# Pacing the first expert-row loads on the sync queue against the node-sum gathers

A Trainium2 kernel in raw Bass, reviewed for correctness before it was run.

## The reference

~~~python
import numpy as np
import jax
import jax.numpy as jnp
def _softmax(x, axis=-1):
    return jax.nn.softmax(x, axis=axis)
def _gelu(x):
    return jax.nn.gelu(x, approximate=True)
def _silu(x):
    return jax.nn.silu(x)
def _sigmoid(x):
    return jax.nn.sigmoid(x)
def _layernorm(x, axis=-1, eps=1e-05):
    m = jnp.mean(x, axis=axis, keepdims=True)
    v = jnp.var(x, axis=axis, keepdims=True)
    return (x - m) / jnp.sqrt(v + eps)
def _scatter_add(tgt, idx, src, axis=0):
    return tgt.at[idx].add(src)
def _segment_sum(src, seg, n):
    return jax.ops.segment_sum(src, seg, n)
kernel_name = 'mk_gnn_ffn_d1_gnn_r32_936020'
def setup_inputs(seed: int=0):
    np.random.seed(seed)
    _w = jnp.asarray
    def _rec_inputs():
        import jax
        import jax.numpy as jnp
        _gk = jax.random.key(seed)
        x = -0.0002117 + 1 * jax.random.normal(jax.random.fold_in(_gk, 1), (3125, 256), jnp.float32)
        _s = jax.random.randint(jax.random.fold_in(_gk, 2), (25000,), 0, 3125, jnp.int32)
        _d = jax.random.randint(jax.random.fold_in(_gk, 3), (25000,), 0, 3125, jnp.int32)
        _loop = jnp.arange(3125, dtype=jnp.int32)
        src = jnp.concatenate([_s, _d, _loop])
        dst = jnp.concatenate([_d, _s, _loop])
        _o = jnp.argsort(dst, stable=True)
        src = src[_o]
        dst = dst[_o]
        edge_weight = jax.random.uniform(jax.random.fold_in(_gk, 12), (53125,), jnp.float32, 0.0, 1)
        return (x, src, dst, edge_weight)
    x, src, dst, edge_weight = _rec_inputs()
    def _L0_gnn_setup():
        import jax, jax.numpy as jnp
        import numpy as np
        N_NODES = 3125
        N_EDGES = 100000
        IN_C = 256
        OUT_C = 256
        key = jax.random.key(seed)
        k1, k2, k3, k4, k5 = jax.random.split(key, 5)
        limit = float(np.sqrt(6.0 / (IN_C + OUT_C)))
        W = jax.random.uniform(k2, (IN_C, OUT_C), jnp.float32, -limit, limit)
        return {'x': jax.random.normal(k1, (N_NODES, IN_C), jnp.float32), 'W': W, 'bias': jnp.zeros((OUT_C,), jnp.float32), 'edge_row': jax.random.randint(k3, (N_EDGES,), 0, N_NODES, jnp.int32), 'edge_col': jax.random.randint(k4, (N_EDGES,), 0, N_NODES, jnp.int32), 'edge_val': jax.random.uniform(k5, (N_EDGES,), jnp.float32)}
    _L0_gnn_all = _L0_gnn_setup()
    _L0_gnn_in = {k: v for k, v in _L0_gnn_all.items() if k in ('W', 'bias')}
    del _L0_gnn_all
    def _L0_ffn_setup():
        import jax, jax.numpy as jnp
        import numpy as np
        B, N, D = (16, 128, 256)
        NUM_EXPERTS, TOP_K, HEADS = (4, 2, 4)
        N_EDGES = 32768
        LN_EPS = 1e-05
        def _layernorm(x, g, b):
            mu = x.mean(-1, keepdims=True)
            var = ((x - mu) ** 2).mean(-1, keepdims=True)
            return (x - mu) * jax.lax.rsqrt(var + LN_EPS) * g + b
        def _forward(x, edge_index, W_gat, att_src, att_dst, b_gat, ln_gamma, ln_beta, W1, b1, W2, b2):
            Bc, Nc, Dc = x.shape
            M = Bc * Nc
            x_flat = x.reshape(M, Dc)
            h = (x_flat @ W_gat).reshape(M, HEADS, NUM_EXPERTS)
            loops = jnp.arange(M, dtype=edge_index.dtype)
            src = jnp.concatenate([edge_index[0], loops])
            dst = jnp.concatenate([edge_index[1], loops])
            a_src = (h * att_src).sum(-1)
            a_dst = (h * att_dst).sum(-1)
            e = jax.nn.leaky_relu(a_src[src] + a_dst[dst], negative_slope=0.2)
            e_max = jax.ops.segment_max(e, dst, num_segments=M)
            ee = jnp.exp(e - e_max[dst])
            denom = jax.ops.segment_sum(ee, dst, num_segments=M)
            alpha = ee / (denom[dst] + 1e-16)
            msg = h[src] * alpha[:, :, None]
            agg = jax.ops.segment_sum(msg, dst, num_segments=M).reshape(M, HEADS * NUM_EXPERTS) + b_gat
            scores = _layernorm(agg, ln_gamma, ln_beta).reshape(M, HEADS, NUM_EXPERTS).mean(1)
            scores = scores.reshape(Bc, Nc, NUM_EXPERTS)
            topk_s, topk_i = jax.lax.top_k(scores, TOP_K)
            w = jax.nn.softmax(topk_s, axis=-1)
            out = jnp.zeros_like(x)
            for ei in range(NUM_EXPERTS):
                g = jnp.where(topk_i == ei, w, 0.0).sum(-1)
                hh = jax.nn.gelu(x @ W1[ei] + b1[ei], approximate=False)
                out = out + g[..., None] * (hh @ W2[ei] + b2[ei])
            return out
        key = jax.random.key(seed)
        ks = jax.random.split(key, 8)
        s = 0.05
        return {'x': jax.random.normal(ks[0], (B, N, D), jnp.float32), 'W_gat': jax.random.normal(ks[1], (D, HEADS * NUM_EXPERTS), jnp.float32) * s, 'att_src': jax.random.normal(ks[2], (HEADS, NUM_EXPERTS), jnp.float32) * s, 'att_dst': jax.random.normal(ks[3], (HEADS, NUM_EXPERTS), jnp.float32) * s, 'b_gat': jnp.zeros((HEADS * NUM_EXPERTS,), jnp.float32), 'ln_gamma': jnp.ones((HEADS * NUM_EXPERTS,), jnp.float32), 'ln_beta': jnp.zeros((HEADS * NUM_EXPERTS,), jnp.float32), 'W1': jax.random.normal(ks[4], (NUM_EXPERTS, D, 2 * D), jnp.float32) * s, 'b1': jnp.zeros((NUM_EXPERTS, 2 * D), jnp.float32), 'W2': jax.random.normal(ks[5], (NUM_EXPERTS, 2 * D, D), jnp.float32) * s, 'b2': jnp.zeros((NUM_EXPERTS, D), jnp.float32), 'edge_index': jax.random.randint(ks[6], (2, N_EDGES), 0, B * N, jnp.int32)}
    _L0_ffn_all = _L0_ffn_setup()
    _L0_ffn_in = {k: v for k, v in _L0_ffn_all.items() if k in ('W_gat', 'att_src', 'att_dst', 'b_gat', 'ln_gamma', 'ln_beta', 'W1', 'b1', 'W2', 'b2', 'edge_index')}
    del _L0_ffn_all
    return {'x': x, 'src': src, 'dst': dst, 'edge_weight': edge_weight, 'L0_gnn_W': _L0_gnn_in['W'], 'L0_gnn_bias': _L0_gnn_in['bias'], 'L0_ffn_W_gat': _L0_ffn_in['W_gat'], 'L0_ffn_att_src': _L0_ffn_in['att_src'], 'L0_ffn_att_dst': _L0_ffn_in['att_dst'], 'L0_ffn_b_gat': _L0_ffn_in['b_gat'], 'L0_ffn_ln_gamma': _L0_ffn_in['ln_gamma'], 'L0_ffn_ln_beta': _L0_ffn_in['ln_beta'], 'L0_ffn_W1': _L0_ffn_in['W1'], 'L0_ffn_b1': _L0_ffn_in['b1'], 'L0_ffn_W2': _L0_ffn_in['W2'], 'L0_ffn_b2': _L0_ffn_in['b2'], 'L0_ffn_edge_index': _L0_ffn_in['edge_index']}
def reference(x, src, dst, edge_weight, L0_gnn_W, L0_gnn_bias, L0_ffn_W_gat, L0_ffn_att_src, L0_ffn_att_dst, L0_ffn_b_gat, L0_ffn_ln_gamma, L0_ffn_ln_beta, L0_ffn_W1, L0_ffn_b1, L0_ffn_W2, L0_ffn_b2, L0_ffn_edge_index):
    import jax
    import jax.numpy as jnp
    def _L0_gnn_ref(x, W, bias, edge_row, edge_col, edge_val):
        import jax, jax.numpy as jnp
        import numpy as np
        N_NODES = 3125
        N_EDGES = 100000
        IN_C = 256
        OUT_C = 256
        h = x @ W
        msgs = h[edge_col] * edge_val[:, None]
        agg = jax.ops.segment_sum(msgs, edge_row, num_segments=N_NODES)
        return agg + bias
    def _L0_ffn_ref(x, W_gat, att_src, att_dst, b_gat, ln_gamma, ln_beta, W1, b1, W2, b2, edge_index):
        import jax, jax.numpy as jnp
        import numpy as np
        B, N, D = (16, 128, 256)
        NUM_EXPERTS, TOP_K, HEADS = (4, 2, 4)
        N_EDGES = 32768
        LN_EPS = 1e-05
        def _layernorm(x, g, b):
            mu = x.mean(-1, keepdims=True)
            var = ((x - mu) ** 2).mean(-1, keepdims=True)
            return (x - mu) * jax.lax.rsqrt(var + LN_EPS) * g + b
        def _forward(x, edge_index, W_gat, att_src, att_dst, b_gat, ln_gamma, ln_beta, W1, b1, W2, b2):
            Bc, Nc, Dc = x.shape
            M = Bc * Nc
            x_flat = x.reshape(M, Dc)
            h = (x_flat @ W_gat).reshape(M, HEADS, NUM_EXPERTS)
            loops = jnp.arange(M, dtype=edge_index.dtype)
            src = jnp.concatenate([edge_index[0], loops])
            dst = jnp.concatenate([edge_index[1], loops])
            a_src = (h * att_src).sum(-1)
            a_dst = (h * att_dst).sum(-1)
            e = jax.nn.leaky_relu(a_src[src] + a_dst[dst], negative_slope=0.2)
            e_max = jax.ops.segment_max(e, dst, num_segments=M)
            ee = jnp.exp(e - e_max[dst])
            denom = jax.ops.segment_sum(ee, dst, num_segments=M)
            alpha = ee / (denom[dst] + 1e-16)
            msg = h[src] * alpha[:, :, None]
            agg = jax.ops.segment_sum(msg, dst, num_segments=M).reshape(M, HEADS * NUM_EXPERTS) + b_gat
            scores = _layernorm(agg, ln_gamma, ln_beta).reshape(M, HEADS, NUM_EXPERTS).mean(1)
            scores = scores.reshape(Bc, Nc, NUM_EXPERTS)
            topk_s, topk_i = jax.lax.top_k(scores, TOP_K)
            w = jax.nn.softmax(topk_s, axis=-1)
            out = jnp.zeros_like(x)
            for ei in range(NUM_EXPERTS):
                g = jnp.where(topk_i == ei, w, 0.0).sum(-1)
                hh = jax.nn.gelu(x @ W1[ei] + b1[ei], approximate=False)
                out = out + g[..., None] * (hh @ W2[ei] + b2[ei])
            return out
        return _forward(x, edge_index, W_gat, att_src, att_dst, b_gat, ln_gamma, ln_beta, W1, b1, W2, b2)
    x = x + _L0_gnn_ref(_layernorm(x, axis=-1), L0_gnn_W, L0_gnn_bias, src, dst, edge_weight)
    x = x + _L0_ffn_ref(_layernorm(x, axis=-1)[None], L0_ffn_W_gat, L0_ffn_att_src, L0_ffn_att_dst, L0_ffn_b_gat, L0_ffn_ln_gamma, L0_ffn_ln_beta, L0_ffn_W1, L0_ffn_b1, L0_ffn_W2, L0_ffn_b2, L0_ffn_edge_index)[0]
    return x
_drawn_inputs = setup_inputs
def setup_inputs(seed=0):
    import zlib
    import numpy as np
    out = dict(_drawn_inputs(seed))
    spreads = {'L0_gnn_bias': (0.0, 0.1),
     'L0_ffn_b_gat': (0.0, 0.1),
     'L0_ffn_ln_gamma': (1.0, 0.2),
     'L0_ffn_ln_beta': (0.0, 0.1),
     'L0_ffn_b1': (0.0, 0.388),
     'L0_ffn_b2': (0.0, 0.294)}
    factors = {'L0_ffn_att_src': 3.552, 'L0_ffn_att_dst': 4.674}
    for name, (base, spread) in spreads.items():
        noise = np.random.default_rng([zlib.crc32(name.encode()), seed]).standard_normal(out[name].shape)
        drawn = base * np.exp(spread * noise) if base else spread * noise
        out[name] = jnp.asarray(drawn.astype(out[name].dtype))
    for name, factor in factors.items():
        out[name] = (out[name] * factor).astype(out[name].dtype)
    return out
~~~

## The kernel before

This version passed the check below.

Parts that the change does not touch are left out, as marked.

~~~python
import concourse.bass as bass
from concourse import mybir
from contextlib import ExitStack
P = 128
class Steps:
    def __init__(self, engine, sem):
        self.engine, self.sem, self.value, self.offset = engine, sem, 0, 0
    def mark(self, instruction):
        self.value += 1
        instruction.then_inc(self.sem, 1)
    def wait(self):
        self.engine.wait_ge(self.sem, self.value + self.offset)
    def wait_but_last(self):
        self.engine.wait_ge(self.sem, self.value + self.offset - 1)
    def done(self, instruction):
        self.mark(instruction)
        self.wait()
    def enter(self, index, per_turn):
        self.begun, self.per_turn, self.offset = self.value, per_turn, index * per_turn
    def leave(self, turns):
        assert self.value == self.begun + self.per_turn, self.value - self.begun
        self.value, self.offset = self.begun + turns * self.per_turn, 0
def gnn_moe_kernel(nc, x, src, dst, edge_weight, W, bias, W_gat, att_src, att_dst, b_gat,
                   ln_gamma, ln_beta, W1, b1, W2, b2, edge_index, out):
    F32, I32, F16, BF16 = mybir.dt.float32, mybir.dt.int32, mybir.dt.float16, mybir.dt.bfloat16
    ALU, ACT, AX = mybir.AluOpType, mybir.ActivationFunctionType, mybir.AxisListType.X
    ds = bass.ds
    N, D = x.shape
    KD = D // P
    NT = -(-N // P)
    N_LAST = N - (NT - 1) * P
    NP_ = NT * P
    E1 = src.shape[0]
    HALF = 13
    POOL_LANES = 9
    G = 2 * HALF
    NG = -(-E1 // (P * G))
    C1 = NG * G
    E1_LAST = E1 - (P - 1) * C1
    U = 8
    K1 = -(-((P * C1 + (P - 1) * NT) // P) // U) * U
    L = -(-(P * G + 2 * (P - 1) * NT) // P // 2) * 2
    EX, _, HID = W1.shape
    KH = HID // P
    HEADS = att_src.shape[0]
    CH = HEADS * EX
    ROW = CH + 2 * HEADS
# ... lines 48 to 53 left out
    CG = -(-C2T // NG)
    SUB = 4
    SUBS = U2 // SUB
    LOOPS = -(-NT // U2)
    COUNT_TURNS = 3
    RANK_0 = COUNT_TURNS
    PLACE_TURN = RANK_0 + T2
    MOVE_0 = PLACE_TURN + 1
    MARK_0 = MOVE_0 + T2
    SLOTS = 6
    C2G = -(-C2 // SLOTS) * SLOTS
    NS = CH + HEADS
# ... lines 66 to 69 left out
    LN_EPS = 1e-5
    BIG = 1e30
    MIDDLE = float(NP_ // 2)
    NO_CHUNK = 4096.0
    GROUPS4 = -(-NT // 4)
    BLK = 512
    TB = BLK // P
    NBLK = NT // TB
    assert NT == NBLK * TB + 1 and NP_ // 2 <= 2048
    ctx = ExitStack()
    with ctx:
        def sb(name, shape, dt=F32):
            return ctx.enter_context(nc.sbuf_tensor(name, shape, dt))
        def sem(name):
            return ctx.enter_context(nc.semaphore(name))
        h_dram = nc.dram_tensor("h_rows", [NP_, D], F32, kind="Internal").ap()
        gat_dram = nc.dram_tensor("gat_rows", [NP_, ROW], F32, kind="Internal").ap()
        sums_dram = nc.dram_tensor("gat_sums", [P * C2, ROW], F32, kind="Internal").ap()
        rows_dram = nc.dram_tensor("gat_key_rows", [C2T, 2, P], F16, kind="Internal").ap()
        y_dram = nc.dram_tensor("expert_rows", [NP_, EX, D], F32, kind="Internal").ap()
# ... lines 90 to 95 left out
        REGION = max(4 * K1 + 9 * C1, (4 * HEADS + 3) * C2)
# ... lines 97 to 127 left out
        CT, n_ = part(big_w, n_, [C2T, NT], BF16)
        TK = C2T // 3
        key_rows, _ = part(big_w, n_, [3, 2 * P], F16)
        key_rows = key_rows.rearrange("p b (v e) -> p b v e", v=2)[0:TK, :, :, :]
        h_ff, _ = part(big_h, 0, [2, KH, BLK])
        olane1, _ = part(big_h, 0, [2, HALF, P])
        GT, _ = part(big_g, 0, [C2G, ROW])
        ochunk, n_ = part(big_g, 0, [2, HALF, L])
        pay_oh, n_ = part(big_g, n_, [2, HALF, 2 * L])
        PT, _ = part(big_g, 0, [C2T + 1, NT])
        y_sb, _ = part(big_y, 0, [2, TB * D])
        y_sb = y_sb.rearrange("p s (t d) -> p s t d", d=D)
        h_out, _ = part(big_y, 0, [T5, D])
        olT = (olT0, part(big_y, 0, [U2, P])[0])
        idx_s, n_ = part(region, 0, [K1], I32)
        w_s, n_ = part(region, n_, [K1])
        loc_s, n_ = part(region, n_, [K1])
        pack_i, n_ = part(region, n_, [K1], I32)
        n_sorting = n_
        lane1, n_ = part(region, n_, [C1])
        chunk1, n_ = part(region, n_, [C1])
        payload, n_ = part(region, n_, [2, C1])
        n_ranked = n_
        dst1, n_ = part(region, n_, [C1], I32)
        tile1, n_ = part(region, n_, [C1])
        n_tiled = n_
        src1, n_ = part(region, n_, [C1], I32)
        place1, n_ = part(region, n_, [C1])
        tmp1, n_ = part(region, n_, [C1], I32)
        lo2, n_ = part(region, n_ranked, [C2T])
        hi2, n_ = part(region, n_, [C2T])
        assert n_ <= n_tiled
        val2, n_ = part(region, n_, [C2T + LOOPS * U2])
        ol1, n_ = part(region, n_, [CG, P], BF16)
        pos2, n_ = part(region, n_sorting, [C2T])
        lane2, n_ = part(region, n_, [C2T + LOOPS * U2])
        col2, n_ = part(region, n_, [C2T + LOOPS * U2])
        tmp2, n_ = part(region, n_, [C2T])
        tmp2i, n_ = part(region, n_, [C2T], I32)
        SCANS = 4 * HEADS
        sums_part, _ = part(region, 0, [SCANS, C2])
        ad_e, n_ = part(region, 0, [HEADS, C2])
        e_e, n_ = part(region, n_, [HEADS, C2])
        f_e, n_ = part(region, n_, [HEADS, C2])
        s_e, n_ = part(region, n_, [HEADS, C2])
        keep, n_ = part(region, n_, [C2])
        drop_f, n_ = part(region, n_, [C2])
        drop_r, n_ = part(region, n_, [C2])
        ident = sb("ident", [P, P])
        tri = sb("tri", [P, P])
        ones = sb("ones", [P, P])
        iota16 = sb("iota16", [P, 512], F16)
        iota_k = sb("iota_k", [P, K1])
        iota_p = sb("iota_p", [P, 1])
        first_g, _ = part(big_h, 0, [NT, NG])
        bias_b = sb("bias_b", [P, D])
        w_sb = sb("w_sb", [P, KD, D])
        wgat_sb = sb("wgat_sb", [P, KD, CH])
        att_b = sb("att_b", [P, 2, CH])
        gam_b = sb("gam_b", [P, 3, CH])
        b1_sb = sb("b1_sb", [P, EX, KH])
        b2_sb = sb("b2_sb", [EX, D])
        mv = sb("mv", [P, NT, 2])
        rstd = sb("rstd", [P, 4, NT])
        eps_c = sb("eps_c", [P, 1])
        xn = sb("xn", [P, T5, D])
        xnT = sb("xnT", [P, T5, KD, P])
        bucket = sb("bucket", [P, 6, NT])
        bucket_i = sb("bucket_i", [P, NT], I32)
        global_chunk = sb("global_chunk", [P, 3, NG])
        ogc = sb("ogc", [L, 2, K1])
        keyc2 = sb("keyc2", [P, C2T])
        rank2 = sb("rank2", [P, C2T])
        stats, _ = part(rank2, 0, [NT, 6])
        tri16 = sb("tri16", [P, P], F16)
        lane_now = sb("lane_now", [P, POOL_LANES])
        group_sb = sb("group_sb", [P, 2, L])
        group_T = sb("group_T", [L, 2, P])
        zero_row = sb("zero_row", [1, K1])
        end_col = sb("end_col", [NT, 1])
        geq = ogc[0:NT, 0, :]
        tile_of_chunk = sb("tile_of_chunk", [1, K1], I32)
        idx_turn = sb("idx_turn", [P, 2, U], I32)
        big_m = sb("big_m", [P, U * (D + P)])
        msgs, n_ = part(big_m, 0, [U, D])
        S1, _ = part(big_m, n_, [U, P])
        cnt = [part(big_m, i * NT * NG, [NT, NG])[0] for i in range(6)]
        cnt_i, _ = part(big_m, 6 * NT * NG, [NT, NG], I32)
        by_g = [part(big_g, i * NT * NG, [NG, NT])[0] for i in range(3)]
        key2 = sb("key2", [P, C2], I32)
        src2 = sb("src2", [P, C2], I32)
        endpos = sb("endpos", [P, NT], I32)
        starts = sb("starts", [P, C2])
        src_sorted = sb("src_sorted", [P, C2G], I32)
        gat_slot = sb("gat_slot", [P, SLOTS, ROW])
        edge_cols = sb("edge_cols", [P, 2, NS])
        across = sb("across", [NS, 3, P + 1])
        carry = sb("carry", [P, 2, NS])
        flag_any = sb("flag_any", [P, 4])
        key_tile, _ = part(starts, 0, [C2], I32)
        node_sums, n_ = part(big_m, 0, [NT, ROW])
        agg, n_ = part(big_m, n_, [NT, CH])
        agg2, n_ = part(big_m, n_, [NT, CH])
        sc4 = sb("sc4", [P, EX, NT])
        gate = sb("gate", [P, EX, NT])
        rank4 = sb("rank4", [P, EX, NT])
        pair = bucket
        gT, n_ = part(big_g, 0, [NT, P])
        gT = gT[0:EX, :, :]
        diag, n_ = part(big_g, n_, [8, P])
        y_in = [part(place, i * EX * D, [EX, D])[0] for place, slots in ((big_h, 4), (big_w, 8), (big_t, 6)) for i in range(slots)]
        YS = len(y_in)
        bank = [ctx.enter_context(nc.psum_tensor(f"bank{i}", [P, 512], F32)) for i in range(8)]
        AGG = 4
        def agg_bank(u):
            return bank[(0, 1, 4, 5)[u % AGG]][:, 0:D]
        names = """ld_src ld_dst ld_wt ld_x ld_w ld_keys ld_ffw pads_set consts dve_step pool_step
            counts_ready counts_mm ends_ready ends_mm geq_ready geq_mm
            var_a std_a xn_ready_a xn_T_a xnT_copied_a proj_mm_a proj_taken_a
            var_b std_b xn_ready_b xn_T_b xnT_copied_b proj_mm_b proj_taken_b xT_done
            hots_ready hots_used group_copied group_T_mm group_T_copied ogc_ready moved_mm
            edges_ready onehot_ready slots_free idx_copied idx_read agg_free
            in_ready place_added bias_added ranks_done lane_hots_ready keys_ready tile_hots_ready squares_ready ol_ready cnt_mm cnt_copied tot2_ready base2_mm places_ready
            keys_T keys_T_copied key_rows_sent olT_squares olT_ready ranked r_mm r_used
            lanes_ready lane_squares lane_hots perm_ready perm_scaled perm_used perm_mm perm_taken
            table_ready table_sent gat_free gat_idx_copied gat_idx_read
            up_mm up_free down_mm down_taken y_ready
            cols_ready cols_T across_ready across_T carried exp_in exp_out
            sums_ready sums_sent var_c std_c wexp_in wexp_out
            gate_ready gate_T gate_T_copied diag_ready gb_mm gb_used out_ready out_sent""".split()
        S = {n: sem(n) for n in names}
        h_sent = [sem(f"h_sent{u}") for u in range(T5)]
        gathered = [sem(f"gathered{u}") for u in range(U)]
        gat_in = [sem(f"gat_in{u}") for u in range(SLOTS)]
        y_stored = [sem(f"y_stored{s}") for s in range(2)]
        rows_landed = [sem(f"rows_landed{s}") for s in range(2)]
        y_loaded = [sem(f"y_loaded{s}") for s in range(YS)]
        sums_in = sem("sums_in")
        block = ctx.enter_context(nc.Block())
        @block.sync
        def _(sp):
            sp.wait_ge(S["pads_set"], 1)
            for place, array, landed in ((src1, src, "ld_src"), (dst1, dst, "ld_dst"),
                                         (payload[:, 0, :], edge_weight, "ld_wt")):
                sp.dma_start(place[0:P - 1, :], array[0:(P - 1) * C1].rearrange("(p c) -> p c", c=C1)).then_inc(S[landed], 16)
                sp.dma_start(place[P - 1:P, 0:E1_LAST], array[(P - 1) * C1:E1].rearrange("(p c) -> p c", p=1)).then_inc(S[landed], 16)
            sp.dma_start(xs[:, 0:NT - 1, :], x[0:(NT - 1) * P, :].rearrange("(t p) d -> p t d", p=P)).then_inc(S["ld_x"], 16)
            sp.dma_start(xs[0:N_LAST, NT - 1, :], x[(NT - 1) * P:N, :]).then_inc(S["ld_x"], 16)
            sp.dma_start(w_sb[:, :, :], W.rearrange("(k p) n -> p k n", p=P)).then_inc(S["ld_w"], 16)
            sp.dma_start(wgat_sb[:, :, :], W_gat.rearrange("(k p) n -> p k n", p=P)).then_inc(S["ld_w"], 16)
            sp.dma_start(bias_b[:, :], bias.unsqueeze(0).to_broadcast([P, D])).then_inc(S["ld_w"], 16)
            for i, v in enumerate((att_src, att_dst)):
                sp.dma_start(att_b[:, i, :], v.rearrange("h e -> (h e)").unsqueeze(0).to_broadcast([P, CH])).then_inc(S["ld_w"], 16)
            for i, v in enumerate((ln_gamma, ln_beta, b_gat)):
                sp.dma_start(gam_b[:, i, :], v.unsqueeze(0).to_broadcast([P, CH])).then_inc(S["ld_w"], 16)
            with nc.allow_non_contiguous_dma(reason="2048 bias words, once"):
                for e in range(EX):
                    sp.dma_start(b1_sb[:, e, :], b1[e, :].rearrange("(j p) -> p j", p=P)).then_inc(S["ld_w"], 16)
            sp.dma_start(b2_sb[:, :], b2).then_inc(S["ld_w"], 16)
            sp.dma_start(key2[:, NT:C2], edge_index[1, :].rearrange("(p c) -> p c", c=C2E)).then_inc(S["ld_keys"], 16)
            sp.dma_start(src2[:, NT:C2], edge_index[0, :].rearrange("(p c) -> p c", c=C2E)).then_inc(S["ld_keys"], 16)
            with sp.Fori(0, NT // T5) as i:
                for u in range(T5):
                    sp.wait_ge(S["proj_taken_a"], 2 + i * T5 + (u + 1))
                    sp.dma_start(h_dram[ds((i * T5 + u) * P, P), :], h_out[:, u, :]).then_inc(h_sent[u], 16)
            sp.wait_ge(S["keys_T_copied"], 6)
            sp.dma_start(rows_dram.rearrange("(b c) v e -> c b v e", b=3), key_rows[:, :, :, :]).then_inc(S["key_rows_sent"], 16)
            sp.wait_ge(S["key_rows_sent"], 16)
            sp.wait_ge(S["moved_mm"], 2 + NG)
            def load_rows(k, side):
                sp.dma_start(rows2[:, side, :, :, :], rows_dram[ds(k * U2, U2), :, :].unsqueeze(0).to_broadcast([P, U2, 2, P])
                             ).then_inc(rows_landed[side], 16)
            for side in range(2):
                load_rows(side, side)
            with sp.Fori(1, T2 // 2) as i:
                for side in range(2):
                    sp.wait_ge(S["ranked"], i * 2 + side - 1)
                    sp.wait_ge(S["olT_ready"], i * 2 + side - 1)
                    load_rows(i * 2 + side, side)
            sp.wait_ge(S["perm_taken"], 1)
            for e in range(EX):
                sp.dma_start(W1_sb[:, :, e, :], W1[e, :, :].rearrange("(k p) n -> p k n", p=P)).then_inc(S["ld_ffw"], 16)
                sp.dma_start(W2_sb[:, e, :, :], W2[e, :, :].rearrange("(k p) n -> p k n", p=P)).then_inc(S["ld_ffw"], 16)
            sp.wait_ge(S["table_ready"], 1)
            sp.dma_start(gat_dram.rearrange("(t p) r -> p t r", p=P), GT[:, 0:NT, :]).then_inc(S["table_sent"], 16)
            def store_y(tile0, tiles, e, nth):
                sp.wait_ge(S["y_ready"], nth)
                sp.dma_start(y_dram[ds(tile0 * P, tiles * P), e, :].rearrange("(t p) d -> p t d", p=P),
                             y_sb[:, e % 2, 0:tiles, :]).then_inc(y_stored[e % 2], 16)
            with sp.Fori(0, NBLK) as i:
                for e in range(EX):
                    store_y(i * TB, TB, e, i * EX + (e + 1))
            for e in range(EX):
                store_y(NBLK * TB, 1, e, NBLK * EX + e + 1)
            for s in range(2):
                sp.wait_ge(y_stored[s], 16 * (EX // 2) * (NBLK + 1))
            sp.wait_ge(S["down_mm"], 2 * TB + EX * (NBLK * TB + 1))
            def load_y(t):
                sp.dma_start(y_in[t % YS], y_dram[t * P:(t + 1) * P, :, :]).then_inc(y_loaded[t % YS], 16)
            for t in range(YS):
                load_y(t)
            for t in range(NT):
                sp.wait_ge(S["out_ready"], t + 1)
                rows = P if t < NT - 1 else N_LAST
                sp.dma_start(out[t * P:t * P + rows, :], xs[0:rows, t, :]).then_inc(S["out_sent"], 16)
                if t + YS < NT:
                    load_y(t + YS)
            sp.wait_ge(S["out_sent"], 16 * NT)
        @block.gpsimd
        def _(pool):
            steps = Steps(pool, S["pool_step"])
            steps.mark(pool.memset(xs[:, NT - 1, :], 0.0))
            for v in (src1, dst1, payload[:, 0, :]):
                steps.mark(pool.memset(v, 0))
            steps.wait()
            pool.nop().then_inc(S["pads_set"], 1)
            steps.mark(pool.memset(ident[:, :], 0.0))
            steps.mark(pool.memset(ones[:, :], 1.0))
            steps.mark(pool.memset(tri[:, :], 1.0))
            steps.mark(pool.memset(first_g[:, :, :], 1.0))
            steps.mark(pool.memset(zero_row[:, :], 0.0))
            steps.mark(pool.memset(eps_c[:, :], LN_EPS))
            for v, pattern, cm in ((iota16[:, :], [[1, 512]], 0), (iota_k[:, :], [[1, K1]], 0), (iota_p[:, :], [[0, 1]], 1)):
                steps.mark(pool.iota(v, pattern=pattern, base=0, channel_multiplier=cm, allow_small_or_imprecise_dtypes=True))
            steps.wait()
            steps.mark(pool.memset(first_g[:, :, 0:1], 0.0))
            steps.mark(pool.affine_select(out=ident[:, :], in_=ident[:, :], compare_op=ALU.not_equal, fill=1.0, base=0,
                                          pattern=[[-1, P]], channel_multiplier=1))
            steps.mark(pool.affine_select(out=tri[:, :], in_=tri[:, :], compare_op=ALU.is_gt, fill=0.0, base=0,
                                          pattern=[[1, P]], channel_multiplier=-1))
            steps.mark(pool.iota(key2[:, 0:NT], pattern=[[P, NT]], base=0, channel_multiplier=1))
            steps.mark(pool.iota(src2[:, 0:NT], pattern=[[P, NT]], base=0, channel_multiplier=1))
            steps.wait()
            steps.done(pool.memset(tri16[:, :], 1.0))
            steps.done(pool.affine_select(out=tri16[:, :], in_=tri16[:, :], compare_op=ALU.is_gt, fill=0.0, base=0,
                                          pattern=[[-1, P]], channel_multiplier=1))
            pool.nop().then_inc(S["consts"], 1)
            pool.wait_ge(S["xn_ready_a"], NT)
            pool.wait_ge(S["ld_w"], 16 * (8 + EX + 1))
            pool.tensor_tensor(xs[:, :, :], xs[:, :, :], bias_b[:, :].unsqueeze(1).to_broadcast([P, NT, D]), ALU.add).then_inc(S["bias_added"], 1)
            steps.done(pool.memset(place1, 0.0))
            pool.nop().then_inc(S["place_added"], T5)
            with pool.Fori(0, NT // T5) as i:
                for u in range(T5):
                    pool.wait_ge(S["in_ready"], 1 + i * T5 + (u + 1))
                    pool.wait_ge(S["place_added"], T5 + i * T5 + u)
                    pool.nop(nofuse=True)
                    pool.tensor_tensor(place1, place1, in5[:, u, :], ALU.add).then_inc(S["place_added"], 1)
            pool.wait_ge(S["ranks_done"], 1)
            with pool.Fori(0, NG) as g:
                pool.wait_ge(S["hots_used"], g * 2 + 1)
                steps.enter(g, 1)
                steps.done(pool.tensor_copy(lane_now[:, :], lane1[:, ds(g * G, POOL_LANES)]))
                steps.leave(NG)
                pool.nop(nofuse=True)
                for c in range(POOL_LANES):
                    last = pool.tensor_scalar(olane1[:, 0, c, :], iota_k[:, 0:P], lane_now[:, c:c + 1], None, ALU.is_equal)
                last.then_inc(S["lane_hots_ready"], 1)
            pool.wait_ge(S["ld_keys"], 32)
            steps.done(pool.memset(val2, 0.0))
            steps.mark(pool.tensor_scalar(val2[:, 0:C2], src2[:, :], MIDDLE, None, ALU.subtract))
            steps.mark(pool.memset(val2[:, C2T:C2T + NT], 1.0))
            steps.wait()
            pool.wait_ge(S["edges_ready"], 1)
            for u in range(T5):
                pool.wait_ge(h_sent[u], 16 * (NT // T5))
            def gather_turn(turn, side, slots, rows, numbers, table, free, copied, landed):
                pool.tensor_copy(idx_turn[:, side, 0:slots], numbers[:, ds(turn * slots, slots)]).then_inc(copied, 1)
                pool.wait_ge(copied, turn + 1)
                for u in range(slots):
                    pool.wait_ge(free, turn * slots + (u + 1))
                    pool.nop(nofuse=True)
                    pool.indirect_dma_start(rows[:, u, :], None, table,
                                            bass.IndirectOffsetOnAxis(ap=idx_turn[:, side, u:u + 1], axis=0)).then_inc(landed[u], 16)
            def gather_all(turns, *how):
                with pool.Fori(0, turns // 2) as i:
                    gather_turn(i * 2, 0, *how)
                    gather_turn(i * 2 + 1, 1, *how)
                for turn in range(turns // 2 * 2, turns):
                    gather_turn(turn, 0, *how)
            gather_all(K1 // U, U, msgs, idx_s, h_dram, S["slots_free"], S["idx_copied"], gathered)
            pool.wait_ge(S["slots_free"], U + K1)
            pool.wait_ge(S["perm_taken"], 1)
            pool.wait_ge(S["table_sent"], 16)
            gather_all(C2G // SLOTS, SLOTS, gat_slot, src_sorted, gat_dram, S["gat_free"], S["gat_idx_copied"], gat_in)
            pool.wait_ge(S["sums_ready"], 1)
            pool.dma_start(sums_dram.rearrange("(p c) r -> p (c r)", p=P), GT[:, 0:C2, :].rearrange("p c r -> p (c r)")).then_inc(S["sums_sent"], 16)
            pool.wait_ge(S["sums_sent"], 16)
            for t in range(NT):
                pool.indirect_dma_start(node_sums[:, t, :], None, sums_dram,
                                        bass.IndirectOffsetOnAxis(ap=endpos[:, t:t + 1], axis=0)).then_inc(sums_in, 16)
        def ln_act(act, which):
            out_rows = (lambda i, u: h_out[:, u, :]) if which == "a" else (lambda i, u: GT[:, ds(i * T5 + u, 1), 0:CH])
            def copy(i, u):
                act.wait_ge(S[f"xn_T_{which}"], T5 + i * T5 + (u + 1))
                act.wait_ge(S[f"proj_mm_{which}"], i * T5 + (u + 1))
                if which == "b":
                    act.wait_ge(S["xT_done"], i * T5 + (u + 1))
                view = bank[u][:, 0:D].rearrange("p (k n) -> p k n", k=KD)
                nc.scalar.activation(xnT[:, u, :, :], view, ACT.Copy).then_inc(S[f"xnT_copied_{which}"], 1)
            def take(i, u, first):
                act.wait_ge(S[f"proj_mm_{which}"], T5 + i * T5 + (u + 1))
                if which == "a" and not first:
                    act.wait_ge(h_sent[u], i * 16)
                width = D if which == "a" else CH
                nc.scalar.activation(out_rows(i, u), bank[5 + u % 3][:, 0:width], ACT.Copy).then_inc(S[f"proj_taken_{which}"], 1)
            def turn(i, first=False):
                for u in range(T5 + 1):
                    if u < T5:
                        copy(i, u)
                    if u:
                        take(i, u - 1, first)
            turn(0, True)
            with act.Fori(1, NT // T5) as i:
                turn(i)
        @block.scalar
        def _(act):
            act.nop().then_inc(S["xnT_copied_a"], T5)
            act.nop().then_inc(S["xnT_copied_b"], T5)
            act.nop().then_inc(S["proj_taken_a"], 2)
            act.nop().then_inc(S["proj_taken_b"], 2)
            act.nop().then_inc(S["group_copied"], 2)
            act.nop().then_inc(S["cnt_copied"], 1)
            act.nop().then_inc(S["perm_scaled"], 1)
            act.nop().then_inc(S["up_free"], KH)
            act.nop().then_inc(S["down_taken"], TB)
            act.wait_ge(S["var_a"], 1)
            nc.scalar.activation(rstd[:, 1, :], rstd[:, 0, :], ACT.Sqrt).then_inc(S["std_a"], 1)
            ln_act(act, "a")
            for n in range(6):
                act.wait_ge(S["keys_T"], n + 1)
                nc.scalar.activation(key_rows[:, n // 2, n % 2, :], bank[n][0:TK, 0:P], ACT.Copy).then_inc(S["keys_T_copied"], 1)
            act.wait_ge(S["keys_ready"], 1)
            act.wait_ge(S["ranks_done"], 1)
            def group_leaves(g, side):
                act.wait_ge(S["hots_used"], g * 2 + 4)
                act.wait_ge(S["group_T_mm"], g + 1)
                nc.scalar.activation(group_sb[:, :, :], bank[3 + side][:, 0:2 * L].rearrange("p (v l) -> p v l", v=2),
                                     ACT.Copy).then_inc(S["group_copied"], 1)
            def counts_leave(g):
                act.wait_ge(S["cnt_mm"], g + 2)
                nc.scalar.activation(CT[:, ds(g * CG, CG), :], bank[0][:, 0:CG * NT].rearrange("p (u t) -> p u t", u=CG),
                                     ACT.Copy).then_inc(S["cnt_copied"], 1)
            def group_T_leaves(g):
                act.wait_ge(S["group_T_mm"], g + 2)
                act.wait_ge(S["moved_mm"], g + 2)
                nc.scalar.activation(group_T[:, :, :], bank[5][0:L, 0:2 * P].rearrange("p (v l) -> p v l", v=2),
                                     ACT.Copy).then_inc(S["group_T_copied"], 1)
            def squares(g):
                for u in range(CG):
                    last = nc.scalar.activation(ol1[:, u, :], iota16[:, 0:P], ACT.Square, scale=-1.0, bias=lo2[:, ds(g * CG + u, 1)])
                last.then_inc(S["squares_ready"], 1)
            def sort_turn(g, side, first=False):
                if not first:
                    group_leaves(g - 1, 1 - side)
                    counts_leave(g - 1)
                squares(g)
                if not first:
                    group_T_leaves(g - 1)
                act.wait_ge(S["squares_ready"], g + 1)
                nc.scalar.activation(ol1, ol1, ACT.Relu, scale=-2.0, bias=ones[:, 0:1]).then_inc(S["ol_ready"], 1)
            sort_turn(0, 0, True)
            sort_turn(1, 1)
            with act.Fori(1, NG // 2) as i:
                for side in range(2):
                    sort_turn(i * 2 + side, side)
            group_leaves(NG - 1, 1)
            counts_leave(NG - 1)
            group_T_leaves(NG - 1)
            act.wait_ge(S["cnt_copied"], NG + 1)
            for t in range(NT):
                last = nc.scalar.activation(PT[:, 1:C2T + 1, t], CT[:, :, t], ACT.Copy, accum_out=bucket[:, 0, t:t + 1])
            last.then_inc(S["tot2_ready"], 1)
            def row_hots(i, side, first):
                k = i * 2 + side
                act.wait_ge(rows_landed[side], i * 16 + 16)
                if not first:
                    act.wait_ge(S["r_mm"], k - 1)
                nc.scalar.activation(olT[side], rows2[:, side, :, 0, :], ACT.Square, scale=-1.0, bias=iota_p[:, 0:1]).then_inc(S["olT_squares"], 1)
                act.wait_ge(S["olT_squares"], k + 1)
                nc.scalar.activation(olT[side], olT[side], ACT.Relu, scale=-2.0, bias=ones[:, 0:1]).then_inc(S["olT_ready"], 1)
            for u in range(T5):
                act.wait_ge(h_sent[u], 16 * (NT // T5))
            for side in range(2):
                row_hots(0, side, True)
            with act.Fori(1, T2 // 2) as i:
                for side in range(2):
                    row_hots(i, side, False)
            act.wait_ge(S["lanes_ready"], 1)
            with act.Fori(0, T2 + LOOPS) as i:
                act.wait_ge(S["perm_scaled"], i * SUBS + 1)
                for u in range(U2):
                    last = nc.scalar.activation(olane2[:, u, :], iota16[:, 0:P], ACT.Square, scale=-1.0, bias=lane2[:, ds(i * U2 + u, 1)])
                last.then_inc(S["lane_squares"], 1)
                act.wait_ge(S["lane_squares"], i + 1)
                nc.scalar.activation(olane2, olane2, ACT.Relu, scale=-2.0, bias=ones[:, 0:1]).then_inc(S["lane_hots"], 1)
                act.wait_ge(S["lane_hots"], i + 1)
                for q in range(SUBS):
                    act.wait_ge(S["perm_used"], i * SUBS + (q + 1))
                    for u in range(q * SUB, (q + 1) * SUB):
                        last = nc.scalar.activation(oval2[:, u, :], olane2[:, u, :], ACT.Copy, scale=val2[:, ds(i * U2 + u, 1)])
# ... lines 529 to 572 left out
            for j in range(GROUPS4):
                tiles = min(4, NT - j * 4)
                act.wait_ge(S["gate_T"], j + 1)
                nc.scalar.activation(gT[:, 4 * j:4 * j + tiles, :],
# ... lines 577 to 607 left out
        def _(pe):
# ... lines 609 to 778 left out
            for j in range(GROUPS4 + 1):
                if j < GROUPS4:
                    if j >= 2:
                        pe.wait_ge(S["gate_T_copied"], j - 1)
                    for t in range(4 * j, min(4 * j + 4, NT)):
                        last = nc.tensor.transpose(bank[2 + j % 2][0:EX, (t % 4) * P:(t % 4 + 1) * P], gate[:, :, t], ident[:, :])
                    last.then_inc(S["gate_T"], 1)
                if j == 0:
                    continue
                pe.wait_ge(S["gate_T_copied"], j)
                for t in range(4 * j - 4, min(4 * j, NT)):
                    if t >= 4:
                        pe.wait_ge(S["gb_used"], t - 3)
                    rows = bank[(0, 1, 4, 5)[t % 4]][:, 0:D]
                    nc.tensor.matmul(rows, gT[:, t, :], b2_sb[:, :], start=True, stop=False)
                    pe.wait_ge(S["diag_ready"], t + 1)
                    pe.wait_ge(y_loaded[t % YS], 16 * (t // YS + 1))
                    for e in range(2):
                        last = nc.tensor.matmul(rows, diag[:, t % 4 * 2 + e, :], y_in[t % YS][:, EX - 2 + e, :], start=False, stop=(e == 1))
                    last.then_inc(S["gb_mm"], 1)
        @block.vector
        def _(dve):
            steps = Steps(dve, S["dve_step"])
            V = nc.vector
# ... lines 803 to 917 left out
            dve.wait_ge(S["geq_mm"], 1)
            steps.done(V.tensor_scalar(tile_of_chunk[:, :], bank[3][0:1, 0:K1], float(NT - 1), None, ALU.min))
            with dve.Fori(0, NT // T5) as i:
                steps.enter(i, T5)
# ... lines 922 to 1022 left out
            def rank_turn(i, side):
# ... lines 1024 to 1026 left out
                for u in range(U):
                    sum_chunk(k + RANK_0, tiles, u)
                    for c in range(2 * u, min(2 * u + 2, U2)):
                        last = V.scalar_tensor_tensor(same[:, c, :], rows2[:, side, c, 1, :], keyc2[:, ds(k * U2 + c, 1)], tri16[:, :],
                                                      ALU.is_equal, ALU.mult, accum_out=rank2[:, ds(k * U2 + c, 1)])
# ... lines 1032 to 1165 left out
            for first in range(0, NS, SCANS):
                n = min(SCANS, NS - first)
                for j in range(n):
                    steps.mark(V.tensor_tensor_scan(sums_part[:, j, :], keep, GT[:, 0:C2, first + j], 0.0, ALU.mult, ALU.add))
# ... lines 1170 to 1175 left out
            dve.nop().then_inc(S["sums_ready"], 1)
            dve.wait_ge(sums_in, 16 * NT)
            den = node_sums[:, :, CH:NS]
            steps.done(V.tensor_scalar(den, den, 1e-16, None, ALU.add))
# ... lines 1180 to 1220 left out
            def add_pair(tiles):
                for t in tiles:
# ... lines 1223 to 1225 left out
                    dve.nop().then_inc(S["out_ready"], 1)
            pairs = [range(t, min(t + 2, NT)) for t in range(0, NT, 2)]
            for n, tiles in enumerate(pairs):
                for e in range(EX - 2):
                    for t in tiles:
                        dve.wait_ge(y_loaded[t % YS], 16 * (t // YS + 1))
                        steps.mark(V.scalar_tensor_tensor(xs[:, t, :], y_in[t % YS][:, e, :], gate[:, e, t:t + 1], xs[:, t, :],
                                                          ALU.mult, ALU.add))
                        if len(tiles) == 2:
# ... lines 1235 to 1241 left out
_NAMES = ["x", "src", "dst", "edge_weight", "L0_gnn_W", "L0_gnn_bias", "L0_ffn_W_gat", "L0_ffn_att_src", "L0_ffn_att_dst",
          "L0_ffn_b_gat", "L0_ffn_ln_gamma", "L0_ffn_ln_beta", "L0_ffn_W1", "L0_ffn_b1", "L0_ffn_W2", "L0_ffn_b2",
          "L0_ffn_edge_index"]
def kernel(**inputs):
# ... lines 1246 to 1251 left out
    for name in _NAMES:
        a = _np.ascontiguousarray(inputs[name])
        arrays[f"in_{name}"] = a
        args.append(nc.dram_tensor(f"in_{name}", a.shape, _mybir.dt.from_np(a.dtype), kind="ExternalInput").ap())
    shape = inputs["x"].shape
    args.append(nc.dram_tensor("out_rows", shape, _mybir.dt.float32, kind="ExternalOutput").ap())
# ... lines 1258 to 1260 left out
~~~

## The change

After the expert rows have been stored, the sync engine prefetches the first YS tiles of them into the `y_in` slots. At about that time the GpSimd queue gathers NT tiles of per-node sums, which the gate needs first. The change spreads the prefetch over the gathers: load `t` is issued only after a proportional share of the gathers has been counted on `sums_in`. The gathers should then not queue behind a burst of large loads, while the prefetch still finishes early enough for the final sum.

~~~diff
--- before.py
+++ after.py
@@ -324,8 +324,9 @@
             sp.wait_ge(S["down_mm"], 2 * TB + EX * (NBLK * TB + 1))
             def load_y(t):
                 sp.dma_start(y_in[t % YS], y_dram[t * P:(t + 1) * P, :, :]).then_inc(y_loaded[t % YS], 16)
             for t in range(YS):
+                sp.wait_ge(sums_in, 16 * min(NT, t * NT // YS + 1))
                 load_y(t)
             for t in range(NT):
                 sp.wait_ge(S["out_ready"], t + 1)
                 rows = P if t < NT - 1 else N_LAST
~~~

## The check

The check is the build for the chip, then a run in the instruction-level simulator with its race detector on. The run must end, and the outputs must be finite and agree with the reference within bounds. The ways it can end:

A. it passes
B. a data race: two accesses to the same memory (SBUF, PSUM or DRAM) that nothing orders, a PSUM bank conflict among them
C. a semaphore race: a wait that different increments can meet, or an increment or clear that is not ordered with a wait and can change what the wait sees
D. deadlock or hang: instructions wait on each other for ever, whether the build finds the cycle, the simulator stops, or the run times out
E. NaN or inf turns up in an output or on the way
F. wrong values: finite, but they differ from the reference by more than the check allows
G. a read of memory that was never written or still holds another tile's data, or an access out of bounds
H. the build refuses the kernel: no space, an operand or instruction that the hardware rules do not allow, or a check of the builder such as low-precision accumulation
I. the chip stops the program with an error

## The review, before the run

**Sizes.** N = 3125 gives NT = 25, which agrees with `assert NT == NBLK * TB + 1` at NBLK = 6. YS is 4 + 8 + 6 = 18. The new line runs 18 times, once before each prefetch.

**Semaphore `sums_in`.** The only producer shown is the GpSimd loop `for t in range(NT): pool.indirect_dma_start(node_sums[:, t, :], ...).then_inc(sums_in, 16)`. It issues 25 gathers back to back, with no wait between them. The total is 400.

The old consumer is `dve.wait_ge(sums_in, 16 * NT)`. It waits for the full total, so the order of completion does not matter to it.

The new consumer waits for `16 * min(NT, t * NT // YS + 1)`. For t = 0..17 that is 16 times 1, 2, 3, 5, 6, 7, 9, 10, 12, 13, 14, 16, 17, 19, 20, 21, 23, 24. Every threshold is below 400, so each one falls while gathers may still be in flight.

**What meets such a wait.** The Trainium skill's page "DMA: Bandwidth & Descriptors" states that a DMA's increment of 16 is the sum of separate engine completions, and that DMAs in flight together are not ordered. It warns that when two of them share a semaphore, an intermediate multiple of 16 can be reached by a mixture. Here the value 16 can come from gather 0, from another gather, or from engine increments of several. The same holds for all 18 thresholds, since no wait ties any gather to the one before it.

The wait protects no data: `load_y` reads `y_dram`, not `node_sums`. A wrong interleaving would therefore shift timing and leave the result alone. A detector that checks semaphores does not need a data consumer, however. A wait below the total of unordered DMA increments is already ambiguous.

The rest of the kernel suggests that this rule is enforced. It uses one semaphore per slot for `gathered`, `gat_in`, `h_sent` and `y_loaded`. Where DMAs in flight together share one semaphore, as with `ld_w`, `ld_keys` and `out_sent`, every wait shown is for the full sum; `ld_w` has 13 DMAs and is waited at 16 * (8 + EX + 1). The new line is the only visible wait on part of a batch in flight.

**Deadlock: closed on the visible code.** The gathers need `sums_ready`, then `sums_sent`. The SP duties visible upstream of them (`table_sent`, row loads, weights) come earlier in SP's program. The visible `y_loaded` waits on PE and DVE come after the sums have been consumed. SP blocking on `sums_in` closes no cycle. The largest threshold is 384, below the 400 that will arrive.

**Slots `y_in`.** They overlay `big_h`, `big_w` and `big_t`. The earlier guards `sp.wait_ge(S["down_mm"], ...)` and `y_stored` remain in front, and the loads only move later. Reuse through `load_y(t + YS)` still follows `out_ready`. Safe.

**DRAM `y_dram`.** All stores are complete on both `y_stored` semaphores before the first load. Safe.

**Tile 18 onward.** These loads are ungated as before, and `y_loaded` counts are unchanged at one increment of 16 per load. Safe.

**Build and numerics.** `sums_in`, NT and YS are in scope. The wait takes a Python integer, and no shape, dtype or arithmetic changes. Safe.

**Least trust.** `sp.wait_ge(sums_in, 16 * min(NT, t * NT // YS + 1))`. It would pass only if the detector took DMAs of one GpSimd queue as completing in issue order, or ignored waits that guard no memory. The separate semaphores in `gathered`, fed by the same queue, speak against the first.

Chances: A 17%, B 2%, C 77%, D 2%, E 0%, F 0%, G 1%, H 1%, I 0%.

Forecast: C.

## The result

The version failed with a semaphore race.

~~~text
SemaphoreRace: SP (I-242) waits for semaphore $247 sums_in >= 16, which can be met by Pool (I-800) (incremented it to 16) and also by Pool (I-863) (incremented it to 352): on hardware the wait may pass after either.
~~~

## The repair

A later version passed the same check. Against the failing version:

~~~diff
--- before.py
+++ after.py
@@ -247,19 +247,19 @@
             var_b std_b xn_ready_b xn_T_b xnT_copied_b proj_mm_b proj_taken_b xT_done
             hots_ready hots_used group_copied group_T_mm group_T_copied ogc_ready moved_mm
             edges_ready onehot_ready slots_free idx_copied idx_read agg_free
             in_ready place_added bias_added ranks_done lane_hots_ready keys_ready tile_hots_ready squares_ready ol_ready cnt_mm cnt_copied tot2_ready base2_mm places_ready
             keys_T keys_T_copied key_rows_sent olT_squares olT_ready ranked r_mm r_used
             lanes_ready lane_squares lane_hots perm_ready perm_scaled perm_used perm_mm perm_taken
             table_ready table_sent gat_free gat_idx_copied gat_idx_read
             up_mm up_free down_mm down_taken y_ready
             cols_ready cols_T across_ready across_T carried exp_in exp_out
-            sums_ready sums_sent var_c std_c wexp_in wexp_out
+            sums_ready sums_sent sums_asked var_c std_c wexp_in wexp_out
             gate_ready gate_T gate_T_copied diag_ready gb_mm gb_used out_ready out_sent""".split()
         S = {n: sem(n) for n in names}
         h_sent = [sem(f"h_sent{u}") for u in range(T5)]
         gathered = [sem(f"gathered{u}") for u in range(U)]
         gat_in = [sem(f"gat_in{u}") for u in range(SLOTS)]
         y_stored = [sem(f"y_stored{s}") for s in range(2)]
         rows_landed = [sem(f"rows_landed{s}") for s in range(2)]
         y_loaded = [sem(f"y_loaded{s}") for s in range(YS)]
         sums_in = sem("sums_in")
@@ -319,19 +319,19 @@
                     store_y(i * TB, TB, e, i * EX + (e + 1))
             for e in range(EX):
                 store_y(NBLK * TB, 1, e, NBLK * EX + e + 1)
             for s in range(2):
                 sp.wait_ge(y_stored[s], 16 * (EX // 2) * (NBLK + 1))
             sp.wait_ge(S["down_mm"], 2 * TB + EX * (NBLK * TB + 1))
             def load_y(t):
                 sp.dma_start(y_in[t % YS], y_dram[t * P:(t + 1) * P, :, :]).then_inc(y_loaded[t % YS], 16)
             for t in range(YS):
-                sp.wait_ge(sums_in, 16 * min(NT, t * NT // YS + 1))
+                sp.wait_ge(S["sums_asked"], min(NT, t * NT // YS + 1))
                 load_y(t)
             for t in range(NT):
                 sp.wait_ge(S["out_ready"], t + 1)
                 rows = P if t < NT - 1 else N_LAST
                 sp.dma_start(out[t * P:t * P + rows, :], xs[0:rows, t, :]).then_inc(S["out_sent"], 16)
                 if t + YS < NT:
                     load_y(t + YS)
             sp.wait_ge(S["out_sent"], 16 * NT)
         @block.gpsimd
@@ -411,18 +411,19 @@
             pool.wait_ge(S["perm_taken"], 1)
             pool.wait_ge(S["table_sent"], 16)
             gather_all(C2G // SLOTS, SLOTS, gat_slot, src_sorted, gat_dram, S["gat_free"], S["gat_idx_copied"], gat_in)
             pool.wait_ge(S["sums_ready"], 1)
             pool.dma_start(sums_dram.rearrange("(p c) r -> p (c r)", p=P), GT[:, 0:C2, :].rearrange("p c r -> p (c r)")).then_inc(S["sums_sent"], 16)
             pool.wait_ge(S["sums_sent"], 16)
             for t in range(NT):
                 pool.indirect_dma_start(node_sums[:, t, :], None, sums_dram,
                                         bass.IndirectOffsetOnAxis(ap=endpos[:, t:t + 1], axis=0)).then_inc(sums_in, 16)
+                pool.nop().then_inc(S["sums_asked"], 1)
         def ln_act(act, which):
             out_rows = (lambda i, u: h_out[:, u, :]) if which == "a" else (lambda i, u: GT[:, ds(i * T5 + u, 1), 0:CH])
             def copy(i, u):
                 act.wait_ge(S[f"xn_T_{which}"], T5 + i * T5 + (u + 1))
                 act.wait_ge(S[f"proj_mm_{which}"], i * T5 + (u + 1))
                 if which == "b":
                     act.wait_ge(S["xT_done"], i * T5 + (u + 1))
                 view = bank[u][:, 0:D].rearrange("p (k n) -> p k n", k=KD)
                 nc.scalar.activation(xnT[:, u, :, :], view, ACT.Copy).then_inc(S[f"xnT_copied_{which}"], 1)
~~~

## Which parts matter

Each of these was run through the same check:

- only the part of the repair at lines 256 to 256 (from `sums_ready sums_sent var_c std_c wexp_in wexp_out`) of the failing version: failed with a semaphore race, as before
- the repair without its part at lines 328 to 328 (from `sp.wait_ge(sums_in, 16 * min(NT, t * NT // YS + 1))`) of the failing version: failed with a semaphore race, as before
- the repair without its part at lines 420 to 420 (from `def ln_act(act, which):`) of the failing version: deadlocked ("DeadlockException: Deadlock detected! / simulate(): machine quiescent with 30 timeline(s) still parked — deadlock: /   core 0 I-2167: parked on SemWait { wait: SyncWait { sync_type: semaphore, id: 203, ant_name: Some("gb_mm"), wait_mode: sem_ge_imm, wait_value: Some(1), wait_reg: None }, receive_overhead_ns: 8 }")

## Why

**The fault.** The GpSimd loop `for t in range(NT): pool.indirect_dma_start(node_sums[:, t, :], ...).then_inc(sums_in, 16)` issues 25 gathers on one semaphore. No wait stands between them. The added line `sp.wait_ge(sums_in, 16 * min(NT, t * NT // YS + 1))` asks for part of that total, while several gathers may be in flight.

**The arithmetic.** With NT = 25 and YS = 4 + 8 + 6 = 18, trip t = 0 gives 16 * min(25, 0 + 1) = 16. Trip t = 1 gives 16 * 2 = 32, and later trips give more. So the wait for `sums_in >= 16` in the message (SP I-242) is the one before the first `load_y`.

In the simulated run, I-800 brought the semaphore to 16. I-863 brought it to 352, which is 16 * 22, so it was the 22nd of the 25 increments. No wait in the printed loop stands between these two gathers, and the check takes them as unordered. By the message, I-863's increment can open the same wait too: the wait may pass after either.

The wait for the full sum, `dve.wait_ge(sums_in, 16 * NT)`, does not have this fault. All 25 increments are needed to reach 400, in whatever order they come. It stood in the version before the change, which passed.

**The repair.** Two lines do the work.

- `pool.nop().then_inc(S["sums_asked"], 1)` after each gather counts gathers issued. These increments come from one engine in its program order, so each value is reached by one particular nop.
- `sp.wait_ge(S["sums_asked"], min(NT, t * NT // YS + 1))` moves the partial waits onto that counter. `sums_in` is left with the wait for 400.

The name `sums_asked` in the list only creates the semaphore. Alone it changed nothing: the run failed with the same race. The repair without that name was not run; by the code, the lookups in `S` would have no entry.

**What the part runs show.** With the SP wait left on `sums_in`, the race came back, so adding the nops does not help by itself.

Without the nop the kernel deadlocked. In code order, SP reaches its wait on `sums_asked` before the first `load_y`, and nothing raises that semaphore. PE comes to `pe.wait_ge(y_loaded[t % YS], ...)` before the matmul that carries `last.then_inc(S["gb_mm"], 1)`. With no load, PE cannot get past that wait, and the printed waiter for `gb_mm >= 1` (I-2167) waits for PE. That waiter is a consequence; the missing increment is the cause.

**Cure or silence.** The ambiguity is really removed. The meaning of the wait changes too: it now follows issue, not landing. The Trainium skill's page "PSUM — Partial Sum Buffer" says an increment on a nop is no completion signal for work dispatched before it. That costs nothing in correctness here, because `load_y` reads `y_dram` and not `node_sums`.

**Not settled.** The message names two increments; it does not say why the 22nd was chosen or whether others would serve as well. Whether either form of pacing makes the kernel faster is not shown.

## On a chip

By the visible code, the effect would be only on timing: a load might start after a different number of gathers, but the wait protects no data, and the earlier version passed without this wait before these loads. The Trainium skill's page "DMA: Bandwidth & Descriptors" supports the ambiguity itself, since transfers in flight on one semaphore can fill an intermediate count between them. No run on a chip is shown.

## The review in hindsight

The review was right, and the deciding step was to set the new thresholds against the producer loop: "Every threshold is below 400, so each one falls while gathers may still be in flight." It followed with "no wait ties any gather to the one before it", which fits what the message reports.

It also kept two questions apart. It found that the wait guards no data and did not take that as a pass: "A detector that checks semaphores does not need a data consumer". The run confirms this.

One of its two remaining doubts was that the detector might take DMAs of one GpSimd queue as completing in issue order. It argued against this from the code, by the separate semaphores in `gathered`, fed by the same queue. The result agrees: two increments from Pool's instructions were treated as unordered.

## What to carry to other kernels

When a change adds a wait on an existing DMA semaphore, list every DMA that increments it and ask whether the threshold is the full sum of all that may be in flight. A partial threshold over unordered DMAs is a semaphore race in this check, even where the wait only paces work and protects no data. If only progress of issue is wanted, count it on a separate semaphore raised in one engine's program order, as the passing version does; that count says nothing about data having landed. Add the increment together with the wait, since the wait without it deadlocked here.
